# A change to a kernel

A Trainium2 kernel in raw Bass. Each change is traced through the code before it is run; then its result is given, and at the end why.

## The inputs

From the reference program:

~~~python
kernel_name = 'mk_seq_postln_d1_jaxref_r4_0c1eed'
~~~

The reference program's inputs, by name, type and shape:

~~~text
L0_attn_x: float32 [2, 2048, 256]
L0_attn_Wd: float32 [256, 256]
L0_attn_bd: float32 [256]
L0_attn_Wi: float32 [256, 256]
L0_attn_bi: float32 [256]
L0_attn_gamma: float32 [256]
L0_attn_beta: float32 [256]
L0_ffn_Wg: float32 [8, 256]
L0_ffn_routing_bias: float32 [8]
L0_ffn_W1: float32 [8, 682, 256]
L0_ffn_W2: float32 [8, 682, 256]
L0_ffn_W3: float32 [8, 256, 682]
L0_ffn_Ws1: float32 [682, 256]
L0_ffn_Ws2: float32 [682, 256]
L0_ffn_Ws3: float32 [256, 682]
~~~

## The kernel

This version passes the check below. Parts that the changes do not touch are left out, as marked.

~~~python
from contextlib import ExitStack
import numpy as np
import concourse.bass as bass
from concourse import mybir
P = 128
ALU = mybir.AluOpType
ACT = mybir.ActivationFunctionType
F32 = mybir.dt.float32
F16 = mybir.dt.float16
U32 = mybir.dt.uint32
AX_X = mybir.AxisListType.X
I32 = mybir.dt.int32
LN_EPS = 1e-5
TT = 512
JT = TT // P
TB = 256
JB = TB // P
XS = 16.0
WS = 64.0
def dims(H, D):
    full = H // P
    rem = H - full * P
    return full, rem, D // P
class Tally:
    def __init__(self, eng, sem, per_turn=0, turn=0, base=0):
        self.eng, self.sem, self.base, self.n = eng, sem, base + turn * per_turn, 0
    def add(self, ins):
        self.n += 1
        return ins.then_inc(self.sem, 1)
    def wait(self):
        self.eng.wait_ge(self.sem, self.base + self.n)
def build(nc, xT, x_tok, small, wpack, out):
    E1 = wpack.shape[0]
    E = E1 - 1
    K = 4
    N, D = x_tok.shape
    B = 2
    H = 682
    FC, REM, KD = dims(H, D)
    NC = FC + 1
    NT = N // P
    NSTEP = N // TT
    AHEAD = 3
    EARLY = NSTEP - AHEAD
    NS = N // TB
    S1 = 9
    S2 = NS - S1
    EXTRA = [0, 1, 2, 2, 2, 1, 1]
    NR = K * N // TB + E
    MW = KD * (2 * FC + 1) * P
    DW = NC * D
    HVS = 4
    SLOTS = 3
    GS = 4
    FIELD_BITS = 7
    FIELD = 1 << FIELD_BITS
    R2 = 64
    BIG = 32768.0
    OG, OB, OR, OC, OGW = 0, D, 2 * D, 2 * D + E, 2 * D + E + 4
    OW = OGW + KD * E
    SM = OW + 2 * KD * D
    NG = K * N // P + E
    assert small.shape[1] == SM and KD == 2 and B == 2 and JB == 2 and NG * P < BIG
    assert HVS == 4 and NC == 6
    assert NT < FIELD and NR < FIELD and (NG + 1) * FIELD ** 2 < 1 << 24
    assert len(EXTRA) == S2 and sum(EXTRA) == S1
    eo = nc.dram_tensor("rows_by_place", [NG * P, D], F32, kind="Internal").ap()
    xs = eo.bitcast(F16)
    ctx = ExitStack()
    with ctx:
        def sb(name, shape, dt):
            return ctx.enter_context(nc.sbuf_tensor(name, shape, dt))
        def sem(name):
            return ctx.enter_context(nc.semaphore(name))
        sm = sb("sm", [P, SM], F32)
        ident = sb("ident", [P, P], F32)
        tri = sb("tri", [P, P], F16)
        ones = sb("ones", [P, P], F16)
        zeros = sb("zeros", [P, D], F32)
        y = sb("y", [P, NT, D], F32)
        y_hl = sb("y_hl", [P, NT, 2, D], F16)
        work = sb("work", [P, 15, KD * TT], F32)
        def kt(n):
            return work[:, n, :].rearrange("p (k t) -> p k t", k=KD)
        def jd(n):
            return work[:, n, :].rearrange("p (j d) -> p j d", j=JT)
        xt, dec, inj, st, u, zr, yb = ([v(2 * n + b) for b in range(B)]
                                       for n, v in enumerate((kt, kt, kt, kt, jd, jd, jd)))
        yT = kt(14)
        hot = work[:, 10, :]
        hot2 = work[:, 11, :]
        SETW = (MW + DW) // (KD * TT) + 1
        assert 2 * SETW <= 10
        ident_h = sb("ident_h", [P, P], F16)
        neg_half = sb("neg_half", [P, JT], F32)
# ... lines 96 to 124 left out
        pad_at = sb("pad_at", [P, E], U32)
        stage = sb("stage", [P, MW + DW], F32)
        wshared = sb("wshared", [P, 2 * (MW + DW)], F16)
        def weight_set(flat):
            return (flat[:, 0:2 * MW].rearrange("p (s n) -> p s n", s=2),
                    flat[:, 2 * MW:2 * (MW + DW)].rearrange("p (s n) -> p s n", s=2))
        wa, w3 = zip(*[weight_set(f) for f in
                       [work[:, w * SETW:(w + 1) * SETW, :].rearrange("p n f -> p (n f)").bitcast(F16)
                        for w in range(2)] + [wshared]])
        SH = 2
        rows = sb("rows", [P, JB, 2 * D], F16)
        xb = sb("xb", [P, 2, KD, TB], F16)
        sil = sb("sil", [P, SLOTS, TB], F32)
        g32 = sb("g32", [P, SLOTS, TB], F32)
        g_hi = sb("g_hi", [P, NC, TB], F16)
        g_lo = sb("g_lo", [P, FC, TB], F16)
        eb = sb("eb", [P, JB, D], F32)
        back = sb("back", [P, GS, D], F32)
        low_room = back
        assert GS == JT
        nmv = sb("nmv", [P, 8, 2], F32)
        nv = sb("nv", [P, 8], F32)
        nr = sb("nr", [P, 8], F32)
        na = sb("na", [P, 8], F32)
        psA = ctx.enter_context(nc.psum_tensor("psA", [P, 4, 512], F32))
        psB = ctx.enter_context(nc.psum_tensor("psB", [P, 2, 512], F32))
        psC = ctx.enter_context(nc.psum_tensor("psC", [P, 2, 512], F32))
        PO = 0
        s_small = sem("s_small")
        s_passed = sem("s_passed")
        s_xt = [sem(f"s_xt{b}") for b in range(B)]
        s_xtok = [sem(f"s_xtok{b}") for b in range(B)]
        s_stage = sem("s_stage")
        s_id = sem("s_id")
        s_const = sem("s_const")
        s_pool = sem("s_pool")
        s_pool2 = sem("s_pool2")
        s_pool3 = sem("s_pool3")
        s_mm = sem("s_mm")
        s_mmfree = sem("s_mmfree")
        s_act = sem("s_act")
        s_dve = sem("s_dve")
        s_scan = sem("s_scan")
        s_st = sem("s_st")
        s_zfree = sem("s_zfree")
        s_mv1 = sem("s_mv1")
        s_mv2 = sem("s_mv2")
        s_rs1 = sem("s_rs1")
        s_rs2 = sem("s_rs2")
# ... lines 174 to 192 left out
        s_padat = sem("s_padat")
        s_wk = sem("s_wk")
        s_scat = [sem(f"s_scat{k}") for k in range(K)]
        s_pads = [sem(f"s_pads{n}") for n in range(2)]
        s_wset = sem("s_wset")
        s_wup = sem("s_wup")
        s_stfree = sem("s_stfree")
        s_rows = sem("s_rows")
        s_fill = sem("s_fill")
        s_xtr = sem("s_xtr")
        s_x = sem("s_x")
        s_hv = sem("s_hv")
        s_sil = sem("s_sil")
        s_g32 = sem("s_g32")
        s_ghi = sem("s_ghi")
        s_g = sem("s_g")
        s_w3 = sem("s_w3")
        s_of = sem("s_of")
        s_eb = sem("s_eb")
        s_eo = sem("s_eo")
        s_back = [sem(f"s_back{q}") for q in range(GS)]
        s_sum = sem("s_sum")
        s_fin = sem("s_fin")
        s_norm = sem("s_norm")
        s_out = sem("s_out")
        block = ctx.enter_context(nc.Block())
        gamma = sm[:, OG:OG + D]
        beta = sm[:, OB:OB + D]
        rb = sm[:, OR:OR + E]
        bd = sm[:, OC:OC + 2]
        bi = sm[:, OC + 2:OC + 4]
        wg = sm[:, OGW:OGW + KD * E]
        wdi = sm[:, OW:OW + 2 * KD * D].rearrange("p (w k e) -> p w k e", w=2, k=KD)
        NCONST = 13
        steps = range(NSTEP)
        def tok(s):
            return (s % B) * (N // B) + s // B * TT
        def counted(eng, sem_, value):
            eng.wait_ge(sem_, value)
            eng.sem_inc(s_passed, 1)
        def one(ap, t):
            return ap[:, bass.ds(t, 1), :].rearrange("p a d -> p (a d)")
        def expert_row(eng, e):
            word = eng.value_load(blocks[0:1, bass.ds(e, 1)], min_val=1, max_val=(NG + 1) * FIELD ** 2 - 1)
            groups = eng.snap(word & (FIELD - 1), min_val=1, max_val=NT)
            first = eng.snap((word >> FIELD_BITS) & (FIELD - 1), min_val=0, max_val=NR)
            group = eng.snap(word >> (2 * FIELD_BITS), min_val=0, max_val=NG)
            return eng.snap(groups >> 1), eng.snap(groups & 1), first, group
        def expert_blocks(eng, e, run):
            full, half, first, group = expert_row(eng, e)
            with eng.If(full > 0):
                with eng.Fori(0, full) as i:
                    run(TB, first + i, group + JB * i)
            after, last = eng.snap(first + full), eng.snap(group + JB * full)
            with eng.If(half > 0):
                run(P, after, last)
        def blocks_until(eng, e):
            full, half, first, _ = expert_row(eng, e)
            return eng.snap(eng.snap(first + full) + half)
        FINISH = [[S1 + i] + list(range(sum(EXTRA[:i]), sum(EXTRA[:i + 1]))) for i in range(S2)]
        def experts(eng, run, first=None):
            with eng.Fori(0, E // 2) as p:
                for w in range(2):
                    if first:
                        first(2 * p + w)
                    expert_blocks(eng, 2 * p + w, lambda T, b, group: run(w, T, b, group))
        @block.sync
        def _(sp):
            sp.dma_start(sm[:, :], small).then_inc(s_small, 16)
            spare = K * N
            def fill_spare():
                sp.wait_ge(s_const, NCONST)
                sp.dma_start(eo[spare:NG * P, :].rearrange("(n p) d -> p n d", p=P),
                             zeros[:, :].unsqueeze(1).to_broadcast([P, NG - spare // P, D])).then_inc(s_fill, 16)
            def load_shared(b, i):
                if not isinstance(b, int) or b > 0:
                    sp.wait_ge(s_xtr, b)
                sp.dma_start(rows[:, :, :], y_hl[:, bass.ds(JB * i, JB), :, :].rearrange("p j s d -> p j (s d)"))\
                    .then_inc(s_rows, 16)
            def load_turned(s):
                if s >= B:
                    sp.wait_ge(s_mm, 4 * (s - B) + 4)
                sp.dma_start(xt[s % B], xT[:, :, tok(s):tok(s) + TT]).then_inc(s_xt[s % B], 16)
            def load_residual(s):
                if s >= B:
                    sp.wait_ge(s_r, s - B + 1)
                sp.dma_start(u[s % B], x_tok[tok(s):tok(s) + TT, :].rearrange("(j p) d -> p j d", p=P))\
                    .then_inc(s_xtok[s % B], 16)
            load_turned(0)
            load_turned(1)
            load_residual(0)
            load_turned(2)
            load_residual(1)
            load_turned(3)
            for s in steps:
                if B <= s + 1 < NSTEP:
                    load_residual(s + 1)
                if s + AHEAD + 1 < NSTEP:
                    load_turned(s + AHEAD + 1)
                if s == 1:
                    fill_spare()
                if s == EARLY:
                    load_shared(0, 0)
            sp.wait_ge(s_hl, NSTEP)
            with sp.Fori(1, S1) as i:
                load_shared(i, i)
            sp.wait_ge(s_blocks, 1)
            def load_rows(T, b, group):
                sp.wait_ge(s_xtr, S1 + b)
                r0 = nc.s_assert_within(sp.snap(group * P), 0, (NG - T // P) * P)
                sp.dma_start(rows[:, 0:T // P, :], xs[bass.ds(r0, T), :].rearrange("(j p) d -> p j d", p=P))\
                    .then_inc(s_rows, 16)
            for e in range(E):
                if e < K:
                    sp.wait_ge(s_scat[e], 16 * NT)
                if e < 2:
                    sp.wait_ge(s_pads[e], 16 * (E - 1 if e else 1))
                expert_blocks(sp, e, load_rows)
            r = blocks_until(sp, E - 1)
            with sp.Fori(S1, NS) as i:
                load_shared(r + i, i)
        @block.gpsimd
        def _(pool):
# ... lines 316 to 336 left out
            pool.iota(iota_r[:, :], pattern=[[P, 1]], base=0, channel_multiplier=1,
                      allow_small_or_imprecise_dtypes=True).then_inc(s_const, 1)
            pool.sem_inc(s_of, 1)
            pool.sem_inc(s_g32, HVS)
            pool.sem_inc(s_g, SLOTS)
# ... lines 342 to 345 left out
            def rstd(mv, rs, mv_sem, s, rs_sem):
                pool.wait_ge(mv_sem, s + 1)
                t.add(pool.tensor_scalar(ve[:, :], mv[:, :, 1], 1.0, LN_EPS, ALU.mult, ALU.add))
                t.wait()
                t.add(pool.tensor_tensor(rs[:, :], ve[:, :], neg_half[:, :], ALU.pow))
                t.wait()
                pool.sem_inc(rs_sem, 1)
            def residual(s):
                b = s % B
                pool.wait_ge(s_twice, s + 1)
                pool.tensor_tensor(u[b], u[b], beta.unsqueeze(1).to_broadcast([P, JT, D]), ALU.add).then_inc(s_u, 1)
            def low_rows(s):
                b = s % B
                g0 = tok(s) // P
                pool.wait_ge(s_hi, s + 1)
                pool.wait_ge(s_scaled, s + 1)
                pool.tensor_tensor(y_hl[:, g0:g0 + JT, 1, :], low_room[:, :, :], y_hl[:, g0:g0 + JT, 0, :],
                                   ALU.subtract).then_inc(s_hl, 1)
            MP = MW // 4
            pieces = [(a * MP, MP) for a in range(4)] + [(MW, DW // 2), (MW + DW // 2, DW // 2)]
            def fetch(n):
                pool.dma_start(stage[:, :], wpack[n]).then_inc(s_stage, 16)
            def parts_of(w, a, m):
                return [(wa[w][:, i, a:a + m] if a < MW else w3[w][:, i, a - MW:a - MW + m]) for i in range(2)]
            def high_part(t, w, a, m):
                t.add(pool.tensor_scalar(parts_of(w, a, m)[0], stage[:, a:a + m], WS, 1.0, ALU.mult, ALU.mult))
                t.add(pool.tensor_scalar(stage[:, a:a + m], stage[:, a:a + m], WS, 1.0, ALU.mult, ALU.mult))
            def low_part(t, w, a, m):
                hi, lo = parts_of(w, a, m)
                full = m if a + m < MW + DW else m - D
                t.add(pool.tensor_tensor(lo[:, 0:full], stage[:, a:a + full], hi[:, 0:full], ALU.subtract))
                if full < m:
                    t.wait()
                    t.add(pool.tensor_tensor(lo[0:R2, full:m], stage[0:R2, a + full:a + m], hi[0:R2, full:m],
                                             ALU.subtract))
            residual(0)
            fetch(0)
            for s in steps:
                b = s % B
                rstd(mv1[b], rs1[b], s_mv1, s, s_rs1)
                if s + 1 < NSTEP:
                    residual(s + 1)
                if 1 <= s <= len(pieces):
                    if s == 1:
                        pool.wait_ge(s_stage, 16)
                    high_part(t, SH, *pieces[s - 1])
                rstd(mv2[b], rs2[b], s_mv2, s, s_rs2)
                if s:
                    low_rows(s - 1)
                if 1 <= s <= len(pieces):
                    low_part(t, SH, *pieces[s - 1])
                    if s == 4:
                        t.wait()
                        pool.sem_inc(s_wup, 1)
                    if s == len(pieces):
                        t.wait()
                        pool.sem_inc(s_wset, 1)
                        fetch(1)
            low_rows(NSTEP - 1)
            def convert(n, w):
                pool.wait_ge(s_stage, 16 * n + 16)
                t = Tally(pool, s_pool2, 3 * len(pieces) + 1, n - 1)
                for a, m in pieces:
                    high_part(t, w, a, m)
                t.wait()
                for a, m in pieces:
                    low_part(t, w, a, m)
                t.wait()
                pool.sem_inc(s_wset, 1)
# ... lines 415 to 426 left out
            for k in range(K):
                for n in range(NT):
                    pool.indirect_dma_start(
                        out=xs, out_offset=bass.IndirectOffsetOnAxis(ap=place[:, k, n:n + 1], axis=0),
                        in_=y_hl[:, n, :, :].rearrange("p s d -> p (s d)"), in_offset=None).then_inc(s_scat[k], 16)
                if k < 2:
                    if k == 0:
                        pool.wait_ge(s_padat, 1)
                    for e in ([0], range(1, E))[k]:
                        pool.indirect_dma_start(
                            out=xs, out_offset=bass.IndirectOffsetOnAxis(ap=pad_at[:, e:e + 1], axis=0),
                            in_=zeros[:, :].bitcast(F16), in_offset=None, bounds_check=NG * P - 1, oob_is_err=False)\
                            .then_inc(s_pads[k], 16)
                if k == 1:
                    convert(2, 1)
                    fetch(3)
            pool.wait_ge(s_blocks, 1)
            t3 = Tally(pool, s_pool3)
            turn = [0]
            def gather(k, n):
                q = turn[0] % GS
                if turn[0] >= GS:
                    pool.wait_ge(s_sum, turn[0] - GS + 1)
                pool.indirect_dma_start(
                    out=back[:, q, :], out_offset=None, in_=eo,
                    in_offset=bass.IndirectOffsetOnAxis(ap=place[:, k, n:n + 1], axis=0)).then_inc(s_back[q], 16)
                turn[0] += 1
            def add_rows(k, n, m):
                q = m % GS
                pool.wait_ge(s_back[q], 16 * (m // GS + 1))
                t3.add(pool.tensor_scalar(back[:, q, :], back[:, q, :], wk[:, n, k:k + 1], 1.0, ALU.mult, ALU.mult))
                t3.wait()
                pool.tensor_tensor(y[:, n, :], y[:, n, :], back[:, q, :], ALU.add).then_inc(s_sum, 1)
            def combine(k):
                order = list(range(NT)) if k < K - 1 else [n for pairs in FINISH for q in pairs
                                                           for n in range(q * JB, (q + 1) * JB)]
                for a, n in enumerate(order):
                    gather(k, n)
                    if a >= GS - 1:
                        add_rows(k, order[a - GS + 1], turn[0] - GS)
                for a in range(NT - GS + 1, NT):
                    add_rows(k, order[a], turn[0] - NT + a)
            pool.wait_ge(s_wk, 1)
            for e in range(E):
                done = blocks_until(pool, e)
                if e + 2 < E:
                    counted(pool, s_w3, done + S1)
                    convert(e + 3, e % 2)
                    if e + 4 <= E:
                        fetch(e + 4)
                if e >= E - K:
                    counted(pool, s_eo, done * 16 + 16)
                    combine(e - (E - K))
        @block.scalar
        def _(act):
            act.wait_ge(s_small, 16)
            def acts(s):
                b = s % B
                if s >= B:
                    act.wait_ge(s_scan, 2 * (s - B) + 2)
                for m in range(KD):
                    act.wait_ge(s_mm, 4 * s + 2 * m + 1)
                    act.activation(dec[b][:, m, :], psA[:, 2 * m, :], ACT.Sigmoid, bias=bd[:, m:m + 1])\
                        .then_inc(s_mmfree, 1)
                    act.wait_ge(s_mm, 4 * s + 2 * m + 2)
                    act.activation(inj[b][:, m, :], psA[:, 2 * m + 1, :], ACT.Identity, bias=bi[:, m:m + 1])\
                        .then_inc(s_mmfree, 1)
            def copies(s, rest=True):
                b = s % B
                g0 = tok(s) // P
                act.wait_ge(s_yb, s + 1)
                act.activation(y_hl[:, g0:g0 + JT, 0, :], yb[b], ACT.Copy, scale=XS).then_inc(s_hi, 1)
                if s:
                    act.wait_ge(s_hl, s)
                act.activation(low_room[:, :, :], yb[b], ACT.Copy, scale=XS).then_inc(s_scaled, 1)
                act.wait_ge(s_yt, s + 1)
                act.activation(yT, psC[:, :, :], ACT.Copy).then_inc(s_yT, 1)
                if rest:
                    copy_y(s)
            def copy_y(s):
                g0 = tok(s) // P
                act.activation(y[:, g0:g0 + JT, :], yb[s % B], ACT.Copy).then_inc(s_ycopy, 1)
            def twice(s):
                act.wait_ge(s_xtok[s % B], 16 * (s // B) + 16)
                act.activation(u[s % B], u[s % B], ACT.Copy, scale=2.0).then_inc(s_twice, 1)
            for s in range(AHEAD):
                acts(s)
                if s == 0:
                    twice(0)
            for s in steps:
# ... lines 517 to 520 left out
                if s + AHEAD < NSTEP:
                    acts(s + AHEAD)
            def ffn_block(g, T=TB, ahead=None, mid=None):
                def silu(c):
                    act.wait_ge(s_hv, NC * g + c + 1)
                    act.wait_ge(s_g32, NC * g + c + 1 - SLOTS + HVS)
                    n = P if c < FC else REM
                    r0 = 0 if c < FC else R2
                    act.activation(sil[r0:r0 + n, c % SLOTS, 0:T], psA[0:n, c % HVS, 0:T], ACT.Silu, scale=1.0 / (XS * WS)).then_inc(s_sil, 1)
                def high(c):
                    act.wait_ge(s_g32, NC * g + c + 1 + HVS)
                    n = P if c < FC else REM
                    act.activation(g_hi[0:n, c, 0:T], g32[0:n, c % SLOTS, 0:T], ACT.Copy).then_inc(s_ghi, 1)
                first = SLOTS if ahead else 1
                for c in range(first):
                    silu(c)
                if ahead:
                    ahead()
                for c in range(first, NC):
                    if ahead:
                        high(c - first)
                        silu(c)
                    else:
                        silu(c)
                        high(c - first)
                    if c == 2 and mid:
                        mid()
                for c in range(NC - first, NC):
                    high(c)
            def expert_rows(w, T, b, group):
                ffn_block(b + S1, T)
                act.wait_ge(s_w3, b + S1 + 1)
                act.wait_ge(s_eo, 16 * b + 16)
                J = T // P
                act.activation(eb[:, 0:J, :], psB[:, 0:J, 0:D], ACT.Copy).then_inc(s_of, 1)
                act.wait_ge(s_of, b + S1 + 2)
                r0 = nc.s_assert_within(act.snap(group * P), 0, (NG - J) * P)
                act.dma_start(eo[bass.ds(r0, T), :].rearrange("(j p) d -> p j d", p=P), eb[:, 0:J, :])\
                    .then_inc(s_eo, 16)
            ffn_block(0, ahead=lambda: copies(NSTEP - 1, rest=False))
            copy_y(NSTEP - 1)
            ffn_block(1)
            act.wait_ge(s_e4, 1)
            act.activation(ex[:, :, :], ex[:, :, :], ACT.Exp).then_inc(s_exp, 1)
            act.activation(nmv[:, 0, 0:2], bd, ACT.Silu).then_inc(s_act, 1)
            act.wait_ge(s_act, 1)
            with act.Fori(2, S1) as g:
                ffn_block(g)
            act.wait_ge(s_blocks, 1)
            experts(act, expert_rows)
            r = blocks_until(act, E - 1)
            stored = [0]
            def store(i):
                act.wait_ge(s_fin, i + 1)
                first, more = FINISH[i][0], FINISH[i][1:]
                for q, m in [(first, 1)] + ([(more[0], len(more))] if more else []):
                    act.dma_start(out[q * TB:(q + m) * TB, :].rearrange("(j p) d -> p j d", p=P),
                                  y[:, q * JB:(q + m) * JB, :]).then_inc(s_out, 16)
                    stored[0] += 1
            for i in range(S2):
                ffn_block(r + S1 + i, mid=(lambda: store(i - 1)) if i else None)
            store(S2 - 1)
            act.wait_ge(s_out, 16 * stored[0])
        @block.tensor
        def _(pe):
            pe.wait_ge(s_small, 16)
            pe.wait_ge(s_const, NCONST)
            def products(s, ms=range(KD)):
                b = s % B
                pe.wait_ge(s_xt[b], 16 * (s // B) + 16)
                for m in ms:
                    for w in range(2):
                        q = 2 * m + w
                        if s:
                            pe.wait_ge(s_mmfree, 4 * (s - 1) + q + 1)
                        for k in range(KD):
                            last = pe.matmul(psA[:, q, :], wdi[:, w, k, m * P:(m + 1) * P], xt[b][:, k, :],
                                             start=(k == 0), stop=(k == KD - 1))
                        last.then_inc(s_mm, 1)
            def states(s):
                b = s % B
                pe.wait_ge(s_scan, 2 * s + 2)
                for h in range(2):
                    if s:
                        pe.wait_ge(s_zfree, 2 * (s - 1) + h + 1)
                    for j in range(2):
                        for m in range(KD):
                            t0 = (2 * h + j) * P
                            last = pe.transpose(psB[:, h, j * D + m * P:j * D + (m + 1) * P],
                                                st[b][:, m, t0:t0 + P], ident[:, :])
                    last.then_inc(s_st, 1)
            def y_turned(s):
                b = s % B
                pe.wait_ge(s_yb, s + 1)
                if s:
                    pe.wait_ge(s_gev, s)
                for k in range(KD):
                    for j in range(JT):
                        last = pe.transpose(psC[:, k, j * P:(j + 1) * P], yb[b][:, j, k * P:(k + 1) * P], ident[:, :])
                last.then_inc(s_yt, 1)
            def gates(s):
                pe.wait_ge(s_yT, s + 1)
                for j in range(JT):
                    for k in range(KD):
                        last = pe.matmul(psC[:, 0, j * E:(j + 1) * E], yT[:, k, j * P:(j + 1) * P],
                                         wg[:, k * E:(k + 1) * E], start=(k == 0), stop=(k == KD - 1))
                last.then_inc(s_gate, 1)
            def ranks():
                pe.wait_ge(s_mask, 1)
                m = mask_h[:, :, :].rearrange("p t e -> p (t e)")
                pe.matmul(psC[:, 1, 0:NT * E], tri[:, :], m, start=True, stop=True)
                pe.matmul(psC[:, 1, NT * E:2 * NT * E], ones[:, :], m, start=True, stop=True).then_inc(s_rank, 1)
            def turn_rows(b, bank=psC[:, PO, :]):
                pe.wait_ge(s_rows, 16 * b + 16)
                turned = bank.bitcast(F16)
                for q in range(2 * KD):
                    for j in range(JB):
                        last = pe.transpose(turned[:, q * TB + j * P:q * TB + (j + 1) * P],
                                            rows[:, j, q * P:(q + 1) * P], ident_h[:, :])
                last.then_inc(s_xtr, 1)
            def up(w, g, chunks, T=TB, nxt=False):
                W = wa[w][:, :, :].rearrange("p s (k c n) -> p s k c n", k=KD, n=P)
                def side(dst, ci):
                    for k in range(KD):
                        for n, (ws, xs_) in enumerate([(0, 0), (0, 1), (1, 0)]):
                            last = pe.matmul(dst, W[:, ws, k, ci, :], xb[:, xs_, k, 0:T],
                                             start=(k == 0 and n == 0), stop=(k == KD - 1 and n == 2))
                    return last
                pe.wait_ge(s_x, g + 1)
                for c in chunks:
                    before = c - 4 if c >= 4 else (c + 4 if c + 4 < NC else c) - NC
                    pe.wait_ge(s_g32, NC * g + before + 1 + HVS)
                    last = side(psA[:, c % HVS, 0:T], 2 * c)
                    if c < FC:
                        last = side(psA[:, c % HVS, TB:TB + T], 2 * c + 1)
                    last.then_inc(s_hv, 1)
                    if c == 2 and nxt:
                        turn_rows(g + 1)
            def down(w, g, T=TB):
                W3 = w3[w][:, :, :].rearrange("p s (c d) -> p s c d", d=D)
                pe.wait_ge(s_of, g + 1)
                for c in range(NC):
                    pe.wait_ge(s_g, NC * g + c + 1 + SLOTS)
                    for j in range(T // P):
                        o = psB[:, j, 0:D]
                        if c < FC:
                            for n, (a, ws) in enumerate([(g_hi, 0), (g_hi, 1), (g_lo, 0)]):
                                pe.matmul(o, a[:, c, j * P:(j + 1) * P], W3[:, ws, c, :],
                                          start=(c == 0 and n == 0), stop=False)
                        else:
                            r = R2 + REM
                            for ws in range(2):
                                last = pe.matmul(o, g_hi[0:r, c, j * P:(j + 1) * P], W3[0:r, ws, c, :],
                                                 start=False, stop=(ws == 1))
                last.then_inc(s_w3, 1)
            def ffn_block(w, g, T=TB, nxt=True):
                up(w, g, range(NC), T, nxt)
                down(w, g, T)
# ... lines 679 to 707 left out
            turn_rows(1)
            ffn_block(SH, 1)
            ffn_block(SH, 2)
            ranks()
            with pe.Fori(3, S1) as g:
                ffn_block(SH, g)
            pe.wait_ge(s_blocks, 1)
            experts(pe, lambda w, T, b, group: ffn_block(w, b + S1, T),
                    first=lambda e: counted(pe, s_wset, e + 2))
            r = blocks_until(pe, E - 1)
            with pe.Fori(S1, NS - 1) as i:
                ffn_block(SH, r + i)
            ffn_block(SH, r + NS - 1, nxt=False)
        @block.vector
        def _(dve):
# ... lines 723 to 725 left out
            def scan(s, m):
                b = s % B
                dve.wait_ge(s_mmfree, 4 * s + 2 * m + 2)
                if m == 0 and s >= B:
                    dve.wait_ge(s_st, 2 * (s - B) + 2)
                if m == 0 and s:
                    t.wait()
                dve.tensor_tensor_scan(st[b][:, m, :], dec[b][:, m, :], inj[b][:, m, :], carry[:, b, m:m + 1],
                                       ALU.mult, ALU.add).then_inc(s_scan, 1)
                if m == KD - 1:
                    dve.wait_ge(s_scan, 2 * s + 2)
                    t.add(dve.tensor_copy(carry[:, b, :], st[b][:, :, TT - 1]))
            def first_norm(s):
# ... lines 739 to 745 left out
                for j in range(JT):
                    ins = dve.bn_aggr(mv1[b][:, j, :], stat[:, j, :])
                ins.then_inc(s_mv1, 1)
                dve.wait_ge(s_mv1, s + 1)
                for j in range(JT):
                    ins = dve.scalar_tensor_tensor(zr[b][:, j, :], psB[:, j // 2, (j % 2) * D:(j % 2 + 1) * D],
                                                   mv1[b][:, j, 0:1], gamma, ALU.subtract, ALU.mult)
                    if j % 2:
                        ins.then_inc(s_zfree, 1)
                if s + 2 < NSTEP:
                    scan(s + 2, 0)
# ... lines 757 to 759 left out
                for j in range(JT):
                    ins = dve.scalar_tensor_tensor(zr[b][:, j, :], zr[b][:, j, :], rs1[b][:, j:j + 1], u[b][:, j, :],
                                                   ALU.mult, ALU.add)
                ins.then_inc(s_r, 1)
                dve.wait_ge(s_r, s + 1)
                for j in range(JT):
# ... lines 766 to 768 left out
                for j in range(JT):
                    ins = dve.bn_aggr(mv2[b][:, j, :], stat[:, j, :])
                ins.then_inc(s_mv2, 1)
            def second_norm(s):
                b = s % B
                dve.wait_ge(s_rs2, s + 1)
                if s >= B:
                    dve.wait_ge(s_ycopy, s - B + 1)
                    dve.wait_ge(s_hl, s - B + 1)
                for j in range(JT):
                    ins = dve.tensor_scalar(yb[b][:, j, :], zr[b][:, j, :], mv2[b][:, j, 0:1], rs2[b][:, j:j + 1],
                                            ALU.subtract, ALU.mult)
                ins.then_inc(s_yb, 1)
            def logits(s):
                g0 = tok(s) // P
                dve.wait_ge(s_gate, s + 1)
                dve.tensor_tensor(gate[:, g0:g0 + JT, :], psC[:, 0, 0:JT * E].rearrange("p (t e) -> p t e", e=E),
                                  rb.unsqueeze(1).to_broadcast([P, JT, E]), ALU.add).then_inc(s_gev, 1)
            def te(ap):
                return ap.unsqueeze(1).to_broadcast([P, NT, E])
            ngroup, nfull, nblock, upto, b_upto, start, limit, tail = (cnt[:, n, :] for n in range(8))
            flat = "p e t -> p (e t)"
            def largest():
                dve.wait_ge(s_gev, NSTEP)
                for n in range(NT):
                    ins = dve.max(top[:, n, :], gate[:, n, :])
                t.add(ins)
                t.wait()
                dve.tensor_tensor(ex[:, :, :], gate[:, :, :], top[:, :, 0:1].to_broadcast([P, NT, E]), ALU.subtract)\
                    .then_inc(s_e4, 1)
            def choose():
                for n in range(NT):
                    ins = dve.max_index(topi[:, n, :], top[:, n, :], gate[:, n, :])
                t.add(ins)
                t.wait()
                t.add(dve.tensor_copy(topf[:, :, :], topi[:, :, 0:K]))
# ... lines 805 to 812 left out
            def count():
# ... lines 814 to 829 left out
                t.wait()
                t.add(dve.tensor_scalar(ngroup, cnt_i[:, 1, :], 1.0, None, ALU.max))
                t.wait()
                t.add(dve.tensor_tensor_scan(upto, one8[:, :], ngroup, 0.0, ALU.mult, ALU.add))
                t.add(dve.tensor_copy(cnt_i[:, 2, :], ngroup))
                t.wait()
                t.add(dve.tensor_tensor(start, upto, ngroup, ALU.subtract))
                t.add(dve.tensor_single_scalar(cnt_i[:, 1, :], cnt_i[:, 2, :], 1, ALU.logical_shift_right))
                t.wait()
                t.add(dve.tensor_copy(nfull, cnt_i[:, 1, :]))
                t.wait()
                t.add(dve.tensor_tensor(nblock, ngroup, nfull, ALU.subtract))
                t.wait()
                t.add(dve.tensor_tensor_scan(b_upto, one8[:, :], nblock, 0.0, ALU.mult, ALU.add))
                t.wait()
                t.add(dve.tensor_tensor(b_upto, b_upto, nblock, ALU.subtract))
                t.wait()
                t.add(dve.scalar_tensor_tensor(nblock, start, float(FIELD), b_upto, ALU.mult, ALU.add))
# ... lines 848 to 850 left out
            def places():
                t.add(dve.tensor_tensor(inc[:, :, :], inc[:, :, :], tot[:, :, :], ALU.subtract))
                t.add(dve.scalar_tensor_tensor(tail, start, float(P), cnt_i[:, 0, :], ALU.mult, ALU.add))
                t.wait()
# ... lines 855 to 864 left out
                for n in range(NT):
                    ins = dve.max(top[:, n, :], key[:, n, :])
                t.add(ins)
                t.wait()
                dve.tensor_scalar(place[:, :, :], top[:, :, 0:K].rearrange("p t k -> p k t"), -1.0, BIG,
                                  ALU.mult, ALU.add).then_inc(s_place, 1)
            def weights():
                t.add(dve.tensor_scalar(limit, upto, float(P), None, ALU.mult))
                t.add(dve.tensor_tensor(pad[:, :], tail, iota_r[:, :].to_broadcast([P, E]), ALU.add))
                t.wait()
                t.add(dve.tensor_scalar(pad[:, :], pad[:, :], 1.0 - P, None, ALU.add))
                t.wait()
                t.add(dve.tensor_tensor(pad2[:, :], pad[:, :], limit, ALU.is_ge))
# ... lines 878 to 890 left out
            def split_x(b, bank=psC[:, PO, :]):
                dve.wait_ge(s_xtr, b + 1)
                dve.tensor_copy(xb[:, :, :, :].rearrange("p s k t -> p (s k t)"), bank.bitcast(F16))\
                    .then_inc(s_x, 1)
            def ffn_block(g, T=TB, nxt=True):
                def gated(c):
                    dve.wait_ge(s_g, NC * g + c + 1)
                    dve.wait_ge(s_sil, NC * g + c + 1)
                    r0, n = (0, P) if c < FC else (R2, REM)
                    src = psA[:, c % HVS, TB:TB + T] if c < FC else psA[R2:R2 + REM, c % HVS, 0:T]
                    dve.scalar_tensor_tensor(g32[0:n, c % SLOTS, 0:T], src, 1.0 / (XS * WS),
                                             sil[r0:r0 + n, c % SLOTS, 0:T], ALU.mult, ALU.mult).then_inc(s_g32, 1)
                def low(c):
                    dve.wait_ge(s_ghi, NC * g + c + 1)
                    if c < FC:
                        dst, n = g_lo[:, c, 0:T], P
                    else:
                        dst, n = g_hi[R2:R2 + REM, c, 0:T], REM
                    dve.tensor_tensor(dst, g32[0:n, c % SLOTS, 0:T], g_hi[0:n, c, 0:T], ALU.subtract).then_inc(s_g, 1)
                for c in range(NC):
                    if c == NC - 1 and nxt:
                        dve.wait_ge(s_hv, NC * (g + 1))
                        split_x(g + 1)
                    gated(c)
                    if c:
                        low(c - 1)
                low(NC - 1)
            def add_shared(g, i):
                dve.wait_ge(s_w3, g + 1)
                for j in range(JB):
                    n = i * JB + j
                    ins = dve.scalar_tensor_tensor(one(y, n), psB[:, j, 0:D], 1.0 / WS, one(y, n), ALU.mult, ALU.add)
                ins.then_inc(s_of, 1)
            t = Tally(dve, s_dve)
            for s in range(2):
                for m in range(KD):
                    scan(s, m)
            for s in steps:
                first_norm(s)
                if s + 2 < NSTEP:
                    scan(s + 2, 1)
                if s == EARLY:
                    split_x(0, psA[:, HVS - 1, :])
                second_norm(s)
                if s:
                    logits(s - 1)
            ffn_block(0, nxt=False)
            logits(NSTEP - 1)
            split_x(1)
            add_shared(0, 0)
            t = Tally(dve, s_route)
            for g, part in enumerate((largest, choose, count, places, weights), start=1):
                part()
                ffn_block(g)
                add_shared(g, g)
            with dve.Fori(6, S1) as g:
                ffn_block(g)
                add_shared(g, g)
            dve.wait_ge(s_blocks, 1)
            experts(dve, lambda w, T, b, group: ffn_block(b + S1, T))
            r = blocks_until(dve, E - 1)
            t = Tally(dve, s_norm)
            def finish(pairs):
                groups = [one(y, q * JB + j) for q in pairs for j in range(JB)]
                m = len(groups)
                for j in range(m):
                    ins = dve.bn_stats(stat[:, j, :], groups[j])
                t.add(ins)
                t.wait()
                for j in range(m):
                    ins = dve.bn_aggr(nmv[:, j, :], stat[:, j, :])
                t.add(ins)
                t.wait()
                v, r_, a = nv[:, 0:m], nr[:, 0:m], na[:, 0:m]
                t.add(dve.tensor_scalar(v, nmv[:, 0:m, 1], LN_EPS, None, ALU.add))
                t.wait()
                t.add(dve.tensor_single_scalar(a.bitcast(I32), v.bitcast(I32), 1, ALU.logical_shift_right))
                t.wait()
                t.add(dve.tensor_scalar(r_.bitcast(I32), a.bitcast(I32), -1.0, float(0x5f3759df), ALU.mult, ALU.add))
                for _ in range(3):
                    t.wait()
                    t.add(dve.tensor_tensor(a, r_, r_, ALU.mult))
                    t.wait()
                    t.add(dve.scalar_tensor_tensor(a, a, -0.5, v, ALU.mult, ALU.mult))
                    t.wait()
                    t.add(dve.scalar_tensor_tensor(r_, a, 1.5, r_, ALU.add, ALU.mult))
                t.wait()
                for j in range(m):
                    ins = dve.tensor_scalar(groups[j], groups[j], nmv[:, j, 0:1], nr[:, j:j + 1],
                                            ALU.subtract, ALU.mult)
                ins.then_inc(s_fin, 1)
            summed = (K - 1) * NT
            for i in range(S2):
                g = r + S1 + i
                ffn_block(g, nxt=i < S2 - 1)
                summed += JB * len(FINISH[i])
                dve.wait_ge(s_sum, summed)
                add_shared(g, S1 + i)
                counted(dve, s_of, g + 2)
                finish(FINISH[i])
def pack(a):
    x = np.asarray(a["L0_attn_x"])
    B, T, D = x.shape
    x_tok = np.ascontiguousarray(x.reshape(B * T, D))
    xT = np.ascontiguousarray(x_tok.T.reshape(D // P, P, B * T).transpose(1, 0, 2))
    def cols(v):
        return np.asarray(v).reshape(D // P, P).T
    def rows(m):
        m = np.asarray(m)
        return m.reshape(D // P, P, -1).transpose(1, 0, 2).reshape(P, -1)
    small = np.concatenate(
        [np.broadcast_to(np.asarray(a[f"L0_attn_{n}"])[None], (P, D)) for n in ("gamma", "beta")]
        + [np.broadcast_to(np.asarray(a["L0_ffn_routing_bias"])[None], (P, a["L0_ffn_routing_bias"].shape[0]))]
        + [cols(a["L0_attn_bd"]), cols(a["L0_attn_bi"]), rows(np.asarray(a["L0_ffn_Wg"]).T)]
        + [rows(a["L0_attn_Wd"]), rows(a["L0_attn_Wi"])], axis=1)
    W1 = np.concatenate([np.asarray(a["L0_ffn_Ws1"])[None], np.asarray(a["L0_ffn_W1"])])
    W2 = np.concatenate([np.asarray(a["L0_ffn_Ws2"])[None], np.asarray(a["L0_ffn_W2"])])
    W3 = np.concatenate([np.asarray(a["L0_ffn_Ws3"])[None], np.asarray(a["L0_ffn_W3"])])
    E1, H, _ = W1.shape
    FC, REM, KD = dims(H, D)
    up = np.zeros((E1, P, KD, 2 * FC + 1, P), W1.dtype)
    for n, w in enumerate((W1, W2)):
        wt = w.transpose(0, 2, 1).reshape(E1, KD, P, H).transpose(0, 2, 1, 3)
        up[:, :, :, n:2 * FC:2, :] = wt[..., :FC * P].reshape(E1, P, KD, FC, P)
        up[:, :, :, 2 * FC, n * 64:n * 64 + REM] = wt[..., FC * P:]
    down = np.zeros((E1, P, FC + 1, D), W3.dtype)
    w3t = W3.transpose(0, 2, 1)
    down[:, :, :FC] = w3t[:, :FC * P].reshape(E1, FC, P, D).transpose(0, 2, 1, 3)
    for n in range(2):
        down[:, n * 64:n * 64 + REM, FC] = w3t[:, FC * P:]
    wpack = np.concatenate([up.reshape(E1, P, -1), down.reshape(E1, P, -1)], axis=2)
    return {"xT": xT, "x_tok": x_tok, "small": np.ascontiguousarray(small), "wpack": np.ascontiguousarray(wpack)}
def kernel(**inputs):
    import concourse.bacc as bacc
    from concourse.bass_utils import run_bass_kernel_spmd
    arrays = pack(inputs)
    nc = bacc.Bacc("TRN2", target_bir_lowering=False, num_devices=1)
    args = [nc.dram_tensor(n, v.shape, mybir.dt.from_np(v.dtype), kind="ExternalInput").ap()
            for n, v in arrays.items()]
    out = nc.dram_tensor("out", arrays["x_tok"].shape, F32, kind="ExternalOutput").ap()
    build(nc, *args, out)
    r = run_bass_kernel_spmd(nc, [arrays], core_ids=[0])
    return r.results[0]["out"].reshape(inputs["L0_attn_x"].shape)
~~~

## The check

Each version is built for the chip and then run in the instruction-level simulator with its race detector on. The run must end, and the outputs must be finite and agree with the reference within bounds. A version can fail by a data race, a semaphore race, a deadlock, NaN or inf, wrong values, a read of memory that it has not written, or a refusal by the build. The simulator fills memory that was never written with NaN and refuses most reads of bytes that still belong to an earlier tile.

## Change 1, to the kernel above

~~~diff
--- before.py
+++ after.py
@@ -45,7 +45,6 @@
     NS = N // TB
     S1 = 9
     S2 = NS - S1
-    EXTRA = [0, 1, 2, 2, 2, 1, 1]
     NR = K * N // TB + E
     MW = KD * (2 * FC + 1) * P
     DW = NC * D
@@ -63,7 +62,9 @@
     assert small.shape[1] == SM and KD == 2 and B == 2 and JB == 2 and NG * P < BIG
     assert HVS == 4 and NC == 6
     assert NT < FIELD and NR < FIELD and (NG + 1) * FIELD ** 2 < 1 << 24
-    assert len(EXTRA) == S2 and sum(EXTRA) == S1
+    OWN = [[], [0, 1], [2], [3], [4], [5], [6]]
+    EXTRA = [0, 2, 1, 3, 1, 2, 0]
+    assert len(EXTRA) == S2 and sum(EXTRA) == S1 and sorted(sum(OWN, [])) == list(range(S2))
     eo = nc.dram_tensor("rows_by_place", [NG * P, D], F32, kind="Internal").ap()
     xs = eo.bitcast(F16)
     ctx = ExitStack()
@@ -146,6 +147,7 @@
         nv = sb("nv", [P, 8], F32)
         nr = sb("nr", [P, 8], F32)
         na = sb("na", [P, 8], F32)
+        nb = sb("nb", [P, 8], F32)
         psA = ctx.enter_context(nc.psum_tensor("psA", [P, 4, 512], F32))
         psB = ctx.enter_context(nc.psum_tensor("psB", [P, 2, 512], F32))
         psC = ctx.enter_context(nc.psum_tensor("psC", [P, 2, 512], F32))
@@ -214,6 +216,7 @@
         s_sum = sem("s_sum")
         s_fin = sem("s_fin")
         s_norm = sem("s_norm")
+        s_normed = sem("s_normed")
         s_out = sem("s_out")
         block = ctx.enter_context(nc.Block())
         gamma = sm[:, OG:OG + D]
@@ -249,7 +252,11 @@
         def blocks_until(eng, e):
             full, half, first, _ = expert_row(eng, e)
             return eng.snap(eng.snap(first + full) + half)
-        FINISH = [[S1 + i] + list(range(sum(EXTRA[:i]), sum(EXTRA[:i + 1]))) for i in range(S2)]
+        FINISH = [[S1 + q for q in OWN[i]] + list(range(sum(EXTRA[:i]), sum(EXTRA[:i + 1]))) for i in range(S2)]
+        LOTS = [i for i in range(S2) if FINISH[i]]
+        ORDER = []
+        for i in range(S2):
+            ORDER += [q for q in [S1 + i] + FINISH[i] if q not in ORDER]
         def experts(eng, run, first=None):
             with eng.Fori(0, E // 2) as p:
                 for w in range(2):
@@ -458,8 +465,7 @@
                 t3.wait()
                 pool.tensor_tensor(y[:, n, :], y[:, n, :], back[:, q, :], ALU.add).then_inc(s_sum, 1)
             def combine(k):
-                order = list(range(NT)) if k < K - 1 else [n for pairs in FINISH for q in pairs
-                                                           for n in range(q * JB, (q + 1) * JB)]
+                order = list(range(NT)) if k < K - 1 else [n for q in ORDER for n in range(q * JB, (q + 1) * JB)]
                 for a, n in enumerate(order):
                     gather(k, n)
                     if a >= GS - 1:
@@ -570,16 +576,23 @@
             experts(act, expert_rows)
             r = blocks_until(act, E - 1)
             stored = [0]
-            def store(i):
-                act.wait_ge(s_fin, i + 1)
-                first, more = FINISH[i][0], FINISH[i][1:]
-                for q, m in [(first, 1)] + ([(more[0], len(more))] if more else []):
-                    act.dma_start(out[q * TB:(q + m) * TB, :].rearrange("(j p) d -> p j d", p=P),
-                                  y[:, q * JB:(q + m) * JB, :]).then_inc(s_out, 16)
-                    stored[0] += 1
+            def store(lot):
+                act.wait_ge(s_fin, lot + 1)
+                pairs = FINISH[LOTS[lot]]
+                for a, n in enumerate([q * JB + j for q in pairs for j in range(JB)]):
+                    ins = act.activation(y[:, n, :], y[:, n, :], ACT.Identity, scale=nr[:, a:a + 1], bias=nb[:, a:a + 1])
+                ins.then_inc(s_normed, 1)
+                act.wait_ge(s_normed, lot + 1)
+                own = [q for q in pairs if q >= S1]
+                for run in [own, [q for q in pairs if q < S1]]:
+                    if run:
+                        q, m = run[0], len(run)
+                        act.dma_start(out[q * TB:(q + m) * TB, :].rearrange("(j p) d -> p j d", p=P),
+                                      y[:, q * JB:(q + m) * JB, :]).then_inc(s_out, 16)
+                        stored[0] += 1
             for i in range(S2):
-                ffn_block(r + S1 + i, mid=(lambda: store(i - 1)) if i else None)
-            store(S2 - 1)
+                ffn_block(r + S1 + i, mid=(lambda: store(LOTS.index(i - 1))) if i - 1 in LOTS else None)
+            store(len(LOTS) - 1)
             act.wait_ge(s_out, 16 * stored[0])
         @block.tensor
         def _(pe):
@@ -950,9 +963,11 @@
             experts(dve, lambda w, T, b, group: ffn_block(b + S1, T))
             r = blocks_until(dve, E - 1)
             t = Tally(dve, s_norm)
-            def finish(pairs):
-                groups = [one(y, q * JB + j) for q in pairs for j in range(JB)]
+            def finish(lot, pairs):
+                groups = [y[:, q * JB + j, :] for q in pairs for j in range(JB)]
                 m = len(groups)
+                if lot:
+                    dve.wait_ge(s_normed, lot)
                 for j in range(m):
                     ins = dve.bn_stats(stat[:, j, :], groups[j])
                 t.add(ins)
@@ -961,7 +976,7 @@
                     ins = dve.bn_aggr(nmv[:, j, :], stat[:, j, :])
                 t.add(ins)
                 t.wait()
-                v, r_, a = nv[:, 0:m], nr[:, 0:m], na[:, 0:m]
+                v, r_, a, mean = nv[:, 0:m], nr[:, 0:m], na[:, 0:m], nmv[:, 0:m, 0]
                 t.add(dve.tensor_scalar(v, nmv[:, 0:m, 1], LN_EPS, None, ALU.add))
                 t.wait()
                 t.add(dve.tensor_single_scalar(a.bitcast(I32), v.bitcast(I32), 1, ALU.logical_shift_right))
@@ -975,19 +990,17 @@
                     t.wait()
                     t.add(dve.scalar_tensor_tensor(r_, a, 1.5, r_, ALU.add, ALU.mult))
                 t.wait()
-                for j in range(m):
-                    ins = dve.tensor_scalar(groups[j], groups[j], nmv[:, j, 0:1], nr[:, j:j + 1],
-                                            ALU.subtract, ALU.mult)
-                ins.then_inc(s_fin, 1)
+                dve.scalar_tensor_tensor(nb[:, 0:m], mean, -1.0, r_, ALU.mult, ALU.mult).then_inc(s_fin, 1)
             summed = (K - 1) * NT
             for i in range(S2):
                 g = r + S1 + i
                 ffn_block(g, nxt=i < S2 - 1)
-                summed += JB * len(FINISH[i])
-                dve.wait_ge(s_sum, summed)
+                dve.wait_ge(s_sum, summed + JB * (ORDER.index(S1 + i) + 1))
                 add_shared(g, S1 + i)
-                counted(dve, s_of, g + 2)
-                finish(FINISH[i])
+                if i in LOTS:
+                    dve.wait_ge(s_sum, summed + JB * (max(ORDER.index(q) for q in FINISH[i]) + 1))
+                    counted(dve, s_of, g + 2)
+                    finish(LOTS.index(i), FINISH[i])
 def pack(a):
     x = np.asarray(a["L0_attn_x"])
     B, T, D = x.shape
~~~

### Trace

1. The hunks in order.
 - The old `EXTRA` is removed.
 - New `OWN` and `EXTRA` tables come with a wider assert.
 - `nb` [P, 8] F32 is added to SBUF.
 - Semaphore `s_normed` is added.
 - `FINISH` is rebuilt, and `LOTS` and `ORDER` are new.
 - `combine(3)` on Pool takes its order from `ORDER`.
 - `store` on ACT now normalises `y` in place with `nr` and `nb`, increments and waits `s_normed`, then issues one or two DMAs.
 - The ACT block loop calls `store` by lot.
 - `finish` on DVE takes a lot number, waits `s_normed`, uses static slices of `y`, and ends with the write of `nb` that increments `s_fin`.
 - The last DVE loop waits on `s_sum` by place in `ORDER`.

2. Sizes. `D` = 256 follows from `KD == 2`. `len(EXTRA) == S2` gives S2 = 7 with S1 = 9, so NS = 16, N = 4096, NT = 32 and NSTEP = 8. New `EXTRA` has length 7 and sum 0+2+1+3+1+2+0 = 9. `OWN` flattened is 0..6. The assert holds.

3. `FINISH` by hand:
 - i=0: []
 - i=1: [9, 10, 0, 1]
 - i=2: [11, 2]
 - i=3: [12, 3, 4, 5]
 - i=4: [13, 6]
 - i=5: [14, 7, 8]
 - i=6: [15]

 Each pair 0..15 occurs once. `LOTS` = [1, 2, 3, 4, 5, 6].
 The largest lot has 4 pairs, so m = 8. `nmv`, `nv`, `nr`, `na` and `nb` all hold 8. The shape of `stat` is in left-out lines; the old largest lot needed 6, and nothing is concluded about 8.

4. `nb` adds 32 bytes per partition, which is small. Its writer is `dve.scalar_tensor_tensor(nb[:, 0:m], mean, -1.0, r_, ...)`, giving -mean*r. The ACT computes y*nr + nb, as the Trainium skill's page "ScalarE: Activation LUTs" gives func(scale*in + bias). That is (y-mean)*r, the same quantity as before. The ACT reads it after `act.wait_ge(s_fin, lot + 1)`. `r_` is complete at the preceding `t.wait()`, and `nr` is complete with it. The operands are SBUF and legal.

5. Could `nr` and `nb` be overwritten while ACT still reads them? The next `finish` has `dve.wait_ge(s_normed, lot)`. For lot 1 the value is 1, incremented by the last ACT activation of lot 0. The ACT queue is in order, and the increment sits on the last one. Closed.

6. Could that wait deadlock? Lot 0 is produced at DVE i=1. ACT calls `store(0)` as `mid` of block i=2, after `silu(2)`. DVE waits `s_normed` 1 only after its own block i=2, which needs the ACT's later work, already past `mid`. The last call inside the loop is i=6 with `LOTS.index(5)` = 4, then `store(5)`. `s_fin` reaches 6. No cycle.

7. Store runs: own [9, 10], [11], [12], [13], [14], [15]; others [0, 1], [2], [3, 4, 5], [6], [7, 8]. All are contiguous, and the DMA follows `act.wait_ge(s_normed, lot + 1)`. The final wait counts 11 DMAs through `stored[0]`. Sound.

8. `ORDER` by hand. The line is `ORDER += [q for q in [S1 + i] + FINISH[i] if q not in ORDER]`. Is each pair put in once? The list on the right is complete before `ORDER` grows, so the test does not see elements of the same turn.
 - i=0: [9].
 - i=1: the source list is [10, 9, 10, 0, 1]; only 9 is in `ORDER`, so [10, 10, 0, 1] is appended.
 - i=2: [11, 11, 2].
 - i=3: [12, 12, 3, 4, 5].
 - i=4: [13, 13, 6].
 - i=5: [14, 14, 7, 8].
 - i=6: [15, 15].

 `ORDER` has 22 entries, not 16. Places: 9→0, 10→1 and 2, 0→3, 1→4, 11→5 and 6, 2→7, 12→8 and 9, 3..5→10..12, 13→13 and 14, 6→15, 14→16 and 17, 7→18, 8→19, 15→20 and 21.

9. `combine(3)` then has 44 entries. `turn[0]` starts at 96. The loop gathers 44 times and calls `add_rows(k, order[a - GS + 1], turn[0] - GS)` for order[0..40], m = 96..136. The tail is `range(NT - GS + 1, NT)`, that is a = 29, 30, 31, with `turn[0]` = 140 and m = 137, 138, 139. Semaphore counts stay matched: `s_sum` ends at 140. But the tail names order[29] = 27 (second entry of pair 13), order[30] = 12 and order[31] = 13 (pair 6), while the slots hold gathers for groups 31, 30 and 31.

10. Values. `add_rows` runs twice for groups 20..29, for example, so the fourth expert's share is doubled in `y` there. Group 31 never gets its own share, since its first entry is order[41]. Group 27 receives group 31's row. The error is a full weighted expert row, not rounding.

11. Ordering with DVE. At i=1 DVE waits `summed + JB * (ORDER.index(10) + 1)` = 96 + 4 = 100, and `add_shared(g, 10)` then reads and writes groups 20 and 21. Pool's second `tensor_tensor(y[:, n, :], ...)` for groups 20 and 21 carries the increments 101 and 102. Pool waits for nothing DVE does after that point: only `s_back` and its own `s_pool3` and `s_sum`. The two read-modify-writes of the same `y` bytes are unordered. The same holds for pair 11 (wait 108, second adds 109 and 110) and pairs 12 to 14.

12. Does the lot wait cover it? For i=1 the maximum index is 4, so the wait is 106, after the second adds; but it stands after `add_shared`, so it does not order that access. Also, the tail write of group 27 carries increment 138, while lot i=4 waits only 96 + 2*16 = 128 before `bn_stats`, the ACT normalisation and the store DMA of pair 13. Groups 12 and 13 carry 139 and 140, beyond even the last wait of 96 + 42 = 138. Nothing orders these with the statistics, activations or DMA reads of pair 6.

13. Could the first adds race too? Pair 9 is at place 0, wait 98, single entry: ordered. The waits use the first index, so first adds are covered, apart from group 31's missing one.

14. Weighing. The duplicate entries are certain, since they are fixed when the program is built. They yield both unordered accesses to `y` between Pool and DVE or ACT, and wrong values. The unordered pair is met during the run at i=1, while the values are compared only after the run ends. No deadlock arises because every count is reached. The forecast is a data race on `y`, with wrong values as the alternative if the detector sees the accesses as separated.

Verdict before the run: it fails with a data race (chance of passing: 2 in 100).

### Result

The version failed with a data race.

~~~text
RaceCondition: Single-core race (core 0)
READ(y) without proper synchronization with prior op WRITE(y) which is Pool instruction #694, but this READ is only synchronized with Pool instructions through #691.
Prior Instruction I-2650 :  PL TensorTensor wait:S[s_pool3]>=101 out=[dt.float32@y_set+5120:[[8192, 128], [1, 256]]] in=[dt.float32@y_set+5120:[[8192, 128], [1, 256]], dt.float32@back_set:[[1024, 128], [1, 256]]] op=AluOpType.add  update:S[s_sum]++1
Current Instruction I-7330 : DVE TensorScalarPtr wait:S[s_w3]>=R[DVE_tmp_7262] out=[dt.float32@y_set+5120:[[8192, 128], [1, 256]]] in=[dt.float32@psB_set:[[1024, 128], [1, 256]], 0.015625, dt.float32@y_set+5120:[[8192, 128], [1, 256]]] op0=AluOpType.mult reverse0=False op1=AluOpType.add reverse1=False apply_transpose=False is_tensor_scalar_addr=False is_scalar_tensor_tensor=True is_tensor_tensor_scan=False negate_second_output=False 
~~~

## Trying a fix

Steps 8 and 11 found this. Offset 5120 is 20 * 256, group 20; Pool's `s_pool3` wait of 101 marks its second add there, while the DVE `TensorScalarPtr` is `add_shared`. `ORDER` must hold each pair once, keeping first places; this also mends steps 9, 10 and 12.

~~~diff
--- before.py
+++ after.py
@@ -257,5 +257,5 @@
         ORDER = []
         for i in range(S2):
-            ORDER += [q for q in [S1 + i] + FINISH[i] if q not in ORDER]
+            ORDER += [q for q in dict.fromkeys([S1 + i] + FINISH[i]) if q not in ORDER]
         def experts(eng, run, first=None):
             with eng.Fori(0, E // 2) as p:
~~~

`ORDER` becomes 9, 10, 0, 1, 11, 2, 12, 3, 4, 5, 13, 6, 14, 7, 8, 15: 16 pairs, 32 groups, matching the tail over `NT`. DVE waits for 98 and 100 first, and `s_sum` ends at 128, the last lot's wait. No Pool add of a pair follows its wait. The remaining risk is a hidden fault in the in-place normalisation, or `stat` with eight groups, though the build accepted it. A pass is likely. Chance of passing: 90 in 100.

The patched version passed the check.

The run confirms that the waits by place in `ORDER` now cover the Pool adds, and that the results agree with the reference; the patched version was not run on a chip. The patch cures the fault: each pair stands in `ORDER` once, so the doubled adds are gone. No wait was added and nothing of the change is given up. The eight groups in `stat` passed too; its shape is in left-out lines.

## Why change 1 failed

The rule is that a wait for a count covers only the increments up to that count. A wait computed from an item's own `index` therefore leaves the adds of its later occurrences uncovered. It follows from the code's counts and from what a wait for a count means.

Before the change, the last `combine` flattened `FINISH`, which names each pair once, and DVE waited for the whole lot's adds before `add_shared`.

A chip would be harmed: the Trainium skill's page "Trainium Architecture — The Big Picture" states that engines synchronise only through semaphores, and the doubled adds and the mismatched tail give wrong sums on any schedule.

The trace in hindsight. The forecast of a data race on `y` was right. Step 8 decided it by writing `ORDER` out to 22 entries, and step 11 then met the reported pair. Recounted: 44 gathers, loop adds m = 96..136, tail m = 137..139, lot waits 106 and 128, last wait 138. Step 3 left the shape of `stat` open for m = 8; the patched version still uses a lot of four pairs and passed. The second fault, doubled and misplaced expert rows from steps 9 and 10, was not run to a comparison; the patched version lacks it, since 16 pairs give 32 entries and the tail from `NT - GS + 1` fits again.

To carry over. When a work order is built by a comprehension that filters against the list it extends, write the list out by hand and check that each item occurs once, since semaphore waits computed with `index` count only the first occurrence and loop tails may assume the old length.
